# A change to a kernel

A Trainium2 kernel in raw Bass. Each change is traced through the code before it is run; then its result is given, and at the end why.

## The inputs

From the reference program:

~~~python
kernel_name = 'mk_decoder_preln_d1_seqx_r8_6490e1'
~~~

The reference program's inputs, by name, type and shape:

~~~text
x: float32 [16, 128, 256]
ctx_512: float32 [16, 128, 64]
L0_attn_Wr: float32 [256, 256]
L0_attn_br: float32 [256]
L0_attn_Wk: float32 [256, 256]
L0_attn_bk: float32 [256]
L0_attn_Wv: float32 [256, 256]
L0_attn_bv: float32 [256]
L0_attn_Wg: float32 [256, 256]
L0_attn_bg: float32 [256]
L0_attn_Wo: float32 [256, 256]
L0_attn_bo: float32 [256]
L0_attn_ln_g: float32 [256]
L0_attn_ln_b: float32 [256]
L0_attn_maa_k: float32 [256]
L0_attn_maa_v: float32 [256]
L0_attn_maa_r: float32 [256]
L0_attn_maa_g: float32 [256]
L0_attn_time_decay: float32 [32]
L0_attn_time_faaaa: float32 [32]
L0_xattn_Wq: float32 [256, 256]
L0_xattn_Wkv_expand: float32 [512, 64]
L0_xattn_Wout: float32 [256, 256]
L0_ffn_router_w: float32 [8, 256]
L0_ffn_w_gate: float32 [8, 256, 176]
L0_ffn_w_up: float32 [8, 256, 176]
L0_ffn_w_down: float32 [8, 176, 256]
L0_ffn_sw_gate: float32 [256, 704]
L0_ffn_sw_up: float32 [256, 704]
L0_ffn_sw_down: float32 [704, 256]
L0_ffn_shared_gate_w: float32 [256]
~~~

## The kernel

This version passes the check below. Parts that the changes do not touch are left out, as marked.

~~~python
from contextlib import ExitStack
import concourse.bass as bass
from concourse import mybir
F32 = mybir.dt.float32
F32R = mybir.dt.float32r
BF16 = mybir.dt.bfloat16
I32 = mybir.dt.int32
ALU = mybir.AluOpType
ACT = mybir.ActivationFunctionType
AX = mybir.AxisListType.X
P = 128
NEG = -1.0e30
def decoder_layer(nc, x, ctx_in, Wr, br, Wk, bk, Wv, bv, Wg, bg, Wo, bo, ln_g, ln_b,
                  maa_k, maa_v, maa_r, maa_g, time_decay, time_faaaa, Wq, Wkv, Wout,
                  router_w, w_gate, w_up, w_down, sw_gate, sw_up, sw_down, shared_gate_w, out):
    B, T, C = x.shape
    H = time_decay.shape[0]
    N = C // H
    L = ctx_in.shape[2]
    XH = 16
    XD = C // XH
    E, _, I = w_gate.shape
    SI = sw_gate.shape[1]
    KC = C // P
    GB = 4
    NG = B // GB
# ... lines 27 to 29 left out
    NF = NR + SI
    FB = -(-NF // P)
    FP = FB * P
# ... lines 33 to 38 left out
    with es:
# ... lines 40 to 45 left out
        def sem(name):
            return es.enter_context(nc.semaphore(name))
        ident = sb("ident", [P, P], F32)
# ... lines 49 to 57 left out
        wDl, rawD = sb_with_view("wDl", "rawD", [P, FB, C])
        wDh, rawS = sb_with_view("wDh", "rawS", [P, FB, C])
# ... lines 60 to 63 left out
        decay = sb("decay", [P, H, P], F32)
# ... lines 65 to 68 left out
        mhalf = sb("mhalf", [P, GB], F32)
# ... lines 70 to 89 left out
        A = sb("A", [P, 10240], F32)
# ... lines 91 to 93 left out
        tokx = A[:, 2048:3072].rearrange("p (b c) -> p b c", b=GB)
# ... lines 95 to 101 left out
        xnT = A[:, R2:R2 + KC * GB * (T + 1)].rearrange("p (k b t) -> p k b t", k=KC, b=GB)
# ... lines 103 to 134 left out
        S = sb("S", [P, 400], F32)
# ... lines 136 to 148 left out
        spare = S[:, 288:289]
        td = S[:, 320:320 + H]
        tf = S[:, 352:352 + H]
        dist = A[:, R2 + 3656:R2 + 3656 + P]
        v_mean = A[:, R2 + 3784:R2 + 3784 + KC * H].rearrange("p (k h) -> p k h", k=KC)
        v_sum = A[:, R2 + 3848:R2 + 3848 + KC * H].rearrange("p (k h) -> p k h", k=KC)
        b_mean = A[:, R2 + 3912:R2 + 3912 + H]
        cwD = nc.dram_tensor("cw_rows", (NG, E + 1, GT), F32, kind="Internal").ap()
        PSB = es.enter_context(nc.psum_tensor("bank", [P, 8, 512], F32))
        PS = [PSB[:, i, :] for i in range(8)]
# ... lines 159 to 177 left out
        decay_low = sem("decay_low")
        decay_high = sem("decay_high")
        bonus_made = sem("bonus_made")
        exp_table = sem("exp_table")
        f_hi = sem("f_hi")
        f_lo = [sem("f_lo_dve"), sem("f_lo_pool")]
# ... lines 184 to 187 left out
        ln_mean = [sem(f"ln_mean{s}") for s in range(3)]
        ln_var = [sem(f"ln_var{s}") for s in range(3)]
        ln_rstd = [sem(f"ln_rstd{s}") for s in range(3)]
# ... lines 191 to 198 stand in the diff
        r_ready = sem("r_ready")
        k_ready = sem("k_ready")
        v_ready = sem("v_ready")
        g_ready = sem("g_ready")
        rbd_ready = sem("rbd_ready")
        vpad_ready = sem("vpad_ready")
        s_ready = sem("s_ready")
# ... lines 206 to 250 left out
        route_ready = sem("route_ready")
        r_step = sem("r_step")
# ... lines 253 to 278 left out
        kv_raw = flatS[:, 3584:4096].rearrange("p (o d l) -> p o d l", o=4, d=2)
        rw_raw = flatS[0:E + 2, 4096:4096 + C]
# ... lines 281 to 287 stand in the diff
        RB = NR // P
        SB = SI // P
        NU = (FB - 1) * P
        FW = [(wGh, wGl, rawG, 0, FP), (wGh, wGl, rawG, 1, FP), (wUh, wUl, rawU, 0, NU), (wUh, wUl, rawU, 1, NU)]
# ... lines 292 to 305 stand in the diff
        def hidden(n):
            return slice(0, P // 2) if packed(n) else slice(0, P)
        def up_part(bank, n):
            return bank[P // 2:P, 0:HT] if packed(n) else bank[:, HT:GT]
        def split_hi(n):
            if n < 4:
                hi, lo, raw, k, width = FW[n]
                return hi[:, k, 0:width], raw[:, k, 0:width]
            if n < 7:
                j0, j1 = FD[n - 4]
                return wDh[:, j0:j1, :], rawD[:, j0:j1, :]
            return wDh[0:64, FB - 1, :], rawD[0:64, FB - 1, :]
# ... lines 318 to 322 left out
        CW_DMAS = [len(expert_rows(n % FB)) for n in range(FN)]
# ... lines 324 to 335 left out
        POINTS = ["n0", "n1", "n2", "n3", "n4", "n5"] + [f"x{b}{p}" for b in range(GB) for p in "abc"] + ["y0", "r0", "r1", "r2", "r3"]
        COUNT = dict(n0=1, n1=2, n2=2, n3=2, n4=1, n5=1, y0=2, r0=2, r1=1, r2=1, r3=1)
# ... lines 338 to 344 left out
        SPLIT_AT_END = dict(act=("y0",) + tuple(f"x{b}b" for b in range(GB)), pool=("n2", "y0") + tuple(f"x{b}b" for b in range(GB)))
        def split_late(engine, g, n):
# ... lines 347 to 353 stand in the diff
            sp.dma_start(td, time_decay.partition_broadcast(P)).then_inc(decay_in, 16)
            sp.dma_start(bvB[:], bv.partition_broadcast(P)).then_inc(bias_in, 16)
# ... lines 356 to 358 left out
            sp.dma_start(tf, time_faaaa.partition_broadcast(P)).then_inc(row_in, 16)
# ... lines 360 to 370 left out
            for w, (raw, we, ws) in enumerate(((rawG, w_gate, sw_gate), (rawU, w_up, sw_up))):
                for k in range(KC):
                    ks = slice(k * P, (k + 1) * P)
                    sp.dma_start(raw[:, k, 0:NR].rearrange("p (e i) -> p e i", e=E), we[:, ks, :].rearrange("e p i -> p e i")).then_inc(f_in[2 * w + k], 16)
                    if w == 0:
                        sp.dma_start(raw[:, k, NR:NF], ws[ks, :]).then_inc(f_in[k], 16)
                        sp.dma_start(raw[:, k, NF:FP], sw_up[ks, NU - NR:SI]).then_inc(f_in[k], 16)
                    else:
                        sp.dma_start(raw[:, k, NR:NU], ws[ks, 0:NU - NR]).then_inc(f_in[2 + k], 16)
            for n, ((j0, j1), src) in enumerate(zip(FD, (wd, wd, sw_down))):
                s0 = (j0 - (RB if j0 >= RB else 0)) * P
                sp.dma_start(rawD[:, j0:j1, :], src[s0:s0 + (j1 - j0) * P, :].rearrange("(j p) c -> p j c", p=P)).then_inc(f_in[4 + n], 16)
            sp.dma_start(rawD[0:64, FB - 1, :], sw_down[SB * P:SI, :]).then_inc(f_in[7], 16)
            def ffn_tick(f, n):
                c = f * FN + n
                if n < FN:
                    if c >= CWS:
                        sp.wait_ge(h_scaled, c - CWS + 1)
                    for a, b, e in expert_rows(n % FB):
                        hs = slice((n // FB) * HT, (n // FB + 1) * HT)
# ... lines 391 to 400 left out
            for g in range(NG):
# ... lines 402 to 408 left out
                if g + 1 < NG:
                    sp.wait_ge(vpad_ready, g * 8 + 8)
                    sp.wait_ge(y_part, g * 8 + 8)
                    sp.dma_start(tokx, x[(g + 1) * GB:(g + 2) * GB].rearrange("b t c -> t b c")).then_inc(x_in, 16)
# ... lines 413 to 434 left out
        def _(pool):
# ... lines 436 to 467 left out
            def layer_rstd(s, g):
                i = 0 if s == 0 else 1
                pool.wait_ge(ln_var[s], g + 1)
                pool.tensor_tensor(rstd[:, i, :], ve[:, i, :], mhalf[:], ALU.pow).then_inc(ln_rstd[s], 1)
            layer_rstd(0, 0)
            def zero_edge(g):
                if g:
                    pool.wait_ge(t_ready, g * 16)
                pool.memset(xnT[:, :, :, 0:1], 0.0).then_inc(edge_zero, 1)
            zero_edge(0)
            def receptance(g, u):
# ... lines 479 to 481 left out
                if u == 0:
                    pool.wait_ge(mask_cols, 1)
                    if g:
                        pool.wait_ge(xn_turned[2], g * 4)
                if u >= 2:
                    pool.wait_ge(s_ready, g * 32 + 4 * (u - 1))
                pool.tensor_tensor(rbd[:, u % 2, :, :], rT[:, m, b * T:(b + 1) * T].unsqueeze(1).to_broadcast([P, 4, T]),
                                   mcol[:].unsqueeze(2).to_broadcast([P, 4, T]), ALU.mult).then_inc(rbd_ready, 1)
            for b in range(GB):
                rows = headsel[32 * b:32 * b + 32]
# ... lines 492 to 500 left out
            def decay_cut_half(n):
                hs = slice(n * H // 2, (n + 1) * H // 2)
                pool.wait_ge(decay_exp, n + 1)
                pool.affine_select(out=decay[:, hs, :], in_=decay[:, hs, :], compare_op=ALU.is_gt, fill=0.0, base=0,
                                   pattern=[[0, H // 2], [1, P]], channel_multiplier=-1).then_inc(decay_cut, 1)
            def diagonal(n):
                hs = slice(H // 2 + n * H // 4, H // 2 + (n + 1) * H // 4)
                pool.wait_ge(decay_cut, 2)
                pool.wait_ge(bonus_made, n + 1)
                pool.tensor_tensor(decay[:, hs, :], decay[:, hs, :], bonus[:, n * H // 4:(n + 1) * H // 4, :], ALU.add).then_inc(decay_high, 1)
# ... lines 511 to 514 left out
            def low_part(f, n):
# ... lines 516 to 518 left out
                pool.tensor_tensor(hT[hr, c % 2, 1, :], hb[hr, c % 2, :], hT[hr, c % 2, 0, :].bitcast(F32),
                                   ALU.subtract).then_inc(h_lo, 1)
            def ffn_tick(f, n):
                if split_late("pool", f + 1, n):
                    low_part(f, n - 1)
                if n < FN:
# ... lines 525 to 527 left out
                    hr = hidden(n)
                    pool.tensor_tensor(hb[hr, c % 2, :], hb[hr, c % 2, :], cwb[hr, c % CWS, :], ALU.mult).then_inc(h_scaled, 1)
            def split_low(n):
# ... lines 531 to 536 stand in the diff
                        ffn_tick(g - 1, n)
                    if name in SPLIT_AT_END["pool"]:
                        low_part(g - 1, n)
                else:
                    for n in LOW_POOL_AT.get(name, ()):
                        if name == "n5":
                            pool.wait_ge(xn_ready[1], GB)
                        split_low(n)
# ... lines 545 to 550 stand in the diff
                        diagonal(1)
                if g == 0:
                    for n in range(3):
# ... lines 554 to 556 left out
                pool.tensor_tensor(res[:, g % 2], res[:, g % 2], boB[:].unsqueeze(1).to_broadcast([P, GB, C]), ALU.add).then_inc(xbo_ready, 1)
                point(g, "n0")
                pool.wait_ge(y_part, g * 8 + 8)
                for w in range(2):
                    other = slice(XD, 2 * XD) if w == 0 else slice(0, XD)
# ... lines 562 to 569 left out
                point(g, "n5")
                for b in range(GB):
                    point(g, f"x{b}a")
                    point(g, f"x{b}b")
                    for i in range(4):
                        pool.wait_ge(p_exp, g * 16 + 4 * b + i + 1)
                        e3 = weights_of(g, b)[:, i, :].rearrange("p (h t) -> p h t", h=4)
                        pool.affine_select(out=e3, in_=e3, compare_op=ALU.is_ge, fill=0.0, base=0,
                                           pattern=[[0, 4], [1, T]], channel_multiplier=-1).then_inc(p_ready, 1)
# ... lines 579 to 584 left out
                layer_rstd(2, g)
                for name in ("r0", "r1", "r2", "r3"):
                    point(g, name)
# ... lines 588 to 593 stand in the diff
                pool.wait_ge(gu_used, LAST_C + n + 1)
                pool.wait_ge(last_cwb_in[n % LAST_CW], last_cwb_landed(n))
                pool.tensor_tensor(h, h, cwb_last[hr, n % LAST_CW, :], ALU.mult).then_inc(h_scaled, 1)
            scale_last(0)
            scale_last(1)
            for n in range(FN):
# ... lines 600 to 603 left out
                pool.tensor_tensor(hT_last[hr, n % LAST_HT, 1, :], hb_last[hr, n % LAST_HB, :],
                                   hT_last[hr, n % LAST_HT, 0, :].bitcast(F32), ALU.subtract).then_inc(h_lo, 1)
        @block.scalar
        def _(act):
# ... lines 608 to 610 left out
            act.activation(td, td, ACT.Exp).then_inc(td_exp, 1)
            def take_weight(n, dst):
                act.wait_ge(w_tp, n + 1)
                act.activation(dst, PS[W_BANK[n]][:, :].rearrange("p (i o) -> p i o", i=KC), ACT.Copy).then_inc(w_taken, 1)
            take_weight(0, wA[:, 0])
            take_weight(1, wA[:, 1])
            take_weight(3, wA[:, 3])
# ... lines 618 to 624 stand in the diff
                for m in range(2) if not key else ():
                    act.wait_ge(proj_done, g * 8 + m + 1)
                    act.activation(rT[:, m, :], PS[r_bank(g, m)][:, :], ACT.Identity, bias=cols[:, BR, m:m + 1]).then_inc(r_ready, 1)
# ... lines 628 to 630 left out
            def take_g(g):
                for m in range(2):
                    act.wait_ge(proj_done, g * 8 + 6 + m + 1)
                    act.activation(gact[:, m, :], PS[4 if m == 0 else 2][:, :], ACT.Silu, bias=cols[:, BG, m:m + 1]).then_inc(g_ready, 1)
            def pad_v(g, u):
                half, b = u // 4, u % 4
                if u == 0:
                    act.wait_ge(v_ready, g * 2 + 2)
# ... lines 639 to 642 left out
                act.activation(vpad[:, u % 2, :].rearrange("p (h n) -> p h n", n=VW)[:, :, 0:N],
                               vt[:, b, half * P:(half + 1) * P].rearrange("p (h n) -> p h n", n=N), ACT.Copy).then_inc(vpad_ready, 1)
            def take_y(g, e):
# ... lines 646 to 648 left out
                act.activation(y_part_of(e), PS[4][:, 0:QT], ACT.Copy).then_inc(y_copied, 1)
                act.activation(y_sq, PS[4][:, 0:QT], ACT.Square).then_inc(y_squared, 1)
            def high_part(f, n):
# ... lines 652 to 655 left out
                act.activation(hT[hidden(n), c % 2, 0, :], hb[hidden(n), c % 2, :], ACT.Copy).then_inc(h_hi, 1)
# ... lines 657 to 670 left out
            def split_high(n):
# ... lines 672 to 674 left out
                hi, raw = split_hi(n)
                act.activation(hi, raw, ACT.Copy).then_inc(f_hi, 1)
            def point(g, name):
                if g:
                    for n in ticks_at(g, name):
                        ffn_tick(g - 1, n)
                    if name in SPLIT_AT_END["act"]:
                        if name[0] == "x":
                            act.activation(spare, mhalf[:, 0:1], ACT.Exp).then_inc(exp_table, 1)
# ... lines 684 to 709 left out
            act.activation(wK[:], PS[W_BANK[W_KV]][:, :], ACT.Copy).then_inc(w_taken, 1)
            act.wait_ge(w_tp, W_RT + 1)
            act.activation(wR[:], PS[W_BANK[W_RT]][:, 0:KC * (E + 2)].rearrange("p (k e) -> p k e", k=KC), ACT.Copy).then_inc(w_taken, 1)
            take_g(0)
            for g in range(NG):
# ... lines 715 to 728 left out
                act.activation(cT, PS[0][:, 0:HT], ACT.Copy).then_inc(cT_ready, 1)
# ... lines 730 to 741 left out
                act.wait_ge(xn_turned[1], g * 4 + 4)
                act.activation(xT1[:, 0, :], PS[1][:, :], ACT.Copy).then_inc(xT1_act, 1)
                point(g, "n5")
                for m in range(2):
                    act.wait_ge(qp_ready, g * 2 + m + 1)
                    act.activation(qT[:, m, :], PS[3 + m][:, :], ACT.Copy, scale=float(XD) ** -0.5).then_inc(q_ready, 1)
                if g == 0:
                    act.activation(spare, mhalf[:, 0:1], ACT.Exp).then_inc(exp_table, 1)
                def take_maxima(b):
                    act.wait_ge(nm_turned, g * 4 + b + 1)
                    act.activation(nmT[:], PS[score_base(g, b)].bitcast(BF16)[:, 0:P], ACT.Copy).then_inc(nmT_ready, 1)
                def exponentials(b, banks):
                    for i in banks:
# ... lines 755 to 759 left out
                        act.activation(weights_of(g, b)[:, i, :], PS[score_base(g, b) + i][:, :], ACT.Exp).then_inc(p_exp, 1)
                def first_heads(b):
# ... lines 762 to 765 left out
                    act.activation(rec, src, ACT.Copy, scale=xcol[:, 1:2]).then_inc(o_copied, 1)
                    act.activation(yT[:, :, b * T:(b + 1) * T], src.rearrange("p (m t) -> p m t", m=KC), ACT.Copy, scale=xcol[:, 0:1]).then_inc(o_copied, 1)
# ... lines 768 to 795 left out
                act.wait_ge(xn_turned[2], g * 4 + 4)
                for k in range(2):
                    act.activation(xTf[:, 0, k, :], PS[k][:, :], ACT.Copy).then_inc(xTf_hi, 1)
                point(g, "r2")
                point(g, "r3")
                if g and g + 1 < NG:
# ... lines 802 to 815 stand in the diff
                        silu_last(n)
                act.wait_ge(cw_turned, g + 1)
                act.activation(cwT, PS[cw_bank(g)][0:E + 1, :], ACT.Copy).then_inc(cwT_ready, 1)
            for n in range(3, SILU_AHEAD):
                silu_last(n)
            for n in range(FN):
# ... lines 822 to 824 left out
                act.activation(hT_last[hidden(n), n % LAST_HT, 0, :], hb_last[hidden(n), n % LAST_HB, :], ACT.Copy).then_inc(h_hi, 1)
# ... lines 826 to 828 left out
        def _(pe):
            mm = nc.tensor.matmul
            def turn_weight(n):
# ... lines 832 to 835 left out
                if n == W_KV:
                    for o in range(4):
                        last = nc.tensor.transpose(bank[:, o * P:(o + 1) * P], kv_raw[:, o].rearrange("p d l -> p (d l)"), ident[:])
                elif n == W_RT:
                    for k in range(KC):
                        last = nc.tensor.transpose(bank[:, k * (E + 2):(k + 1) * (E + 2)], rw_raw[:, k * P:(k + 1) * P],
                                                   ident[0:E + 2, 0:E + 2])
                else:
                    for i in range(KC):
                        for o in range(KC):
                            last = nc.tensor.transpose(bank[:, i * C + o * P:i * C + (o + 1) * P],
                                                       sq_raw[n][:, o, i * P:(i + 1) * P], ident[:])
                last.then_inc(w_tp, 1)
            def turn_norm(s, g, src, bank):
                for b in range(GB):
# ... lines 851 to 853 left out
                    last.then_inc(xn_turned[s], 1)
# ... lines 855 to 861 left out
            def project(g, i, parts=range(2)):
                for m in parts:
# ... lines 864 to 871 left out
                    elif n == 7:
                        pe.wait_ge(v_ready, g * 2 + 1)
                    for k in range(KC):
                        c = 2 * i + k
                        pe.wait_ge(xm_ready, g * 8 + c + 1)
                        if i == 2:
                            for b in range(2):
                                t = slice((2 * m + b) * T, (2 * m + b + 1) * T)
# ... lines 880 to 888 left out
            def gate_up(f, n):
                c, hf, j = f * FN + n, n // FB, n % FB
                js, t = slice(j * P, (j + 1) * P), slice(hf * HT, (hf + 1) * HT)
# ... lines 892 to 895 left out
                if f == NG - 1:
# ... lines 897 to 899 left out
                    elif n >= 5:
                        pe.wait_ge(gu_used, c - 4)
                elif c >= 2:
# ... lines 903 to 910 left out
            def down(f, n):
                c, hf, j = f * FN + n, n // FB, n % FB
# ... lines 913 to 918 stand in the diff
                for b in range(2):
                    t = slice(b * T, (b + 1) * T)
                    o = PS[7][:, b * C:(b + 1) * C]
                    mm(o, hi[:, t], wDh[hr, j, :], start=(j == 0 and b == 0), stop=False, skip_group_check=True)
                    mm(o, hi[:, t], wDl[hr, j, :], start=False, stop=False, skip_group_check=True)
                    last = mm(o, lo[:, t], wDh[hr, j, :], start=False, stop=j == FB - 1, skip_group_check=True)
# ... lines 925 to 934 left out
            def turn_routing(g):
                pe.wait_ge(cw_ready, g + 1)
                for b in range(GB):
                    last = nc.tensor.transpose(PS[cw_bank(g)][0:E + 1, b * T:(b + 1) * T], cw[:, b, :], ident[:])
# ... lines 939 to 944 left out
            turn_norm(0, 0, tokx, 2)
# ... lines 946 to 955 left out
            for g in range(NG):
                def scores(u):
                    m, t = u // 4, slice((u % 4) * T, (u % 4 + 1) * T)
# ... lines 959 to 966 stand in the diff
                    for i in range(4):
# ... lines 968 to 981 stand in the diff
                    b, e = u % 4, u // 2
                    if u % 2 == 0 and e:
# ... lines 984 to 986 left out
                    for j in range(4):
                        for i in range(4):
                            a = (4 * i + j) * VW - j * N
                            last = mm(PS[4][32 * i:32 * i + 32, (b % 2) * T:(b % 2 + 1) * T], vpad[:, u % 2, a:a + VW],
                                      att[:, (u % 2) * 4 + i, j * T:(j + 1) * T], start=j == 0, stop=j == 3, skip_group_check=True)
                    last.then_inc(y_part, 1)
                def variance(e):
                    m, pair = e // 2, e % 2
                    pe.wait_ge(y_squared, g * 4 + e + 1)
                    for q in range(2):
                        b = 2 * pair + q
                        last = mm(PS[4][32 * b:32 * b + 32, (2 + m) * P:(3 + m) * P], headvar[:, m, :], y_sq[:, q * T:(q + 1) * T],
# ... lines 999 to 1011 left out
                for q in range(2):
                    last = nc.tensor.transpose(PS[0][:, q * T:(q + 1) * T], cx[:, 2 * q:2 * q + 2, :].rearrange("p b l -> p (b l)"), ident[:])
# ... lines 1014 to 1016 left out
                for m in range(2):
                    for e in range(2):
                        rows = slice(L * e, L * e + L)
                        mm(PS[1 + e][:, m * HT:(m + 1) * HT], wK[rows, m * P:(m + 1) * P], cT[rows, :], start=m == 0, stop=True,
                           skip_group_check=True).then_inc(kp_ready, 1)
                for q in range(2):
                    for e in range(2):
                        rows = slice(L * e, L * e + L)
# ... lines 1025 to 1037 left out
                for m in range(2):
                    for b in range(GB):
                        rows = slice(32 * b, 32 * b + 32)
# ... lines 1041 to 1076 left out
                def query_scores(b):
# ... lines 1078 to 1091 left out
                    for m in range(2):
                        for i in range(4):
                            rows = slice(32 * i, 32 * i + 32)
# ... lines 1095 to 1100 left out
                def key_scores(b):
                    t = slice(b * T, (b + 1) * T)
                    pe.wait_ge(nmT_ready, g * 4 + b + 1)
                    for h in range(4):
                        for i in range(4):
                            rows = slice(32 * i, 32 * i + 32)
                            mm(PS[score_base(g, b) + i][:, h * T:(h + 1) * T], selc[rows, 4 * i + h:4 * i + h + 1].to_broadcast([32, P]), nmT[rows, :],
                               start=h == 0, stop=False, skip_group_check=True)
                    for h in range(4):
                        for i in range(4):
                            rows = slice(32 * i, 32 * i + 32)
# ... lines 1112 to 1168 left out
                halves = 2 if g else 3
# ... lines 1170 to 1190 left out
                for k in range(KC):
                    for z in range(2):
                        for b in range(GB):
                            last = mm(PS[0][32 * b:32 * b + E + 2, 0:P], wR[:, k, :], xTf[:, z, k, b * T:(b + 1) * T].bitcast(F32),
# ... lines 1195 to 1198 left out
                elif g + 1 < NG:
# ... lines 1200 to 1203 left out
                nc.tensor.transpose(PS[0][:, P:2 * P], lgT, ident[:]).then_inc(route_ready, 1)
                if g == 0:
                    project(1, 3, (1,))
                elif g + 1 < NG:
# ... lines 1208 to 1210 left out
                    for n in range(4):
                        gate_up(g, n)
                if g:
# ... lines 1214 to 1220 stand in the diff
                if n + AHEAD < FN:
                    gate_up(NG - 1, n + AHEAD)
                down(NG - 1, n)
        @block.vector
        def _(dve):
            tt, ts, stt = nc.vector.tensor_tensor, nc.vector.tensor_scalar, nc.vector.scalar_tensor_tensor
# ... lines 1227 to 1232 left out
            def half_means(s, g, q):
# ... lines 1234 to 1237 left out
                if q:
                    dve.wait_ge(ln_mean[s], g * 4 + GB)
                    ts(ve[:, i, :], mv[:, i, :, 1], LN_EPS, None, ALU.add).then_inc(ln_var[s], 1)
            def layer_stats(s, g, src):
# ... lines 1242 to 1248 left out
                ts(ve[:, i, :], mv[:, i, :, 1], LN_EPS, None, ALU.add).then_inc(ln_var[s], 1)
            def layer_apply(s, g, src, dst, batches=range(GB)):
                i = 0 if s == 0 else 1
                dve.wait_ge(ln_rstd[s], g + 1)
                for b in batches:
                    ts(dst[:, b, :], src[:, b, :], mv[:, i, b, 0:1], rstd[:, i, b:b + 1], ALU.subtract, ALU.mult).then_inc(xn_ready[s], 1)
            nc.vector.memset(rw_raw, 0.0).then_inc(rw_zero, 1)
            dve.wait_ge(consts, HEADVAR_MADE)
            nc.vector.tensor_reduce(mcol[:], headvar[:, 0, 0:P // N].rearrange("p (q j) -> p j q", j=4), AX, ALU.add).then_inc(head_step, 1)
            dve.wait_ge(head_step, 1)
            ts(mcol[:], mcol[:], float(N), None, ALU.mult).then_inc(mask_cols, 1)
            dve.wait_ge(mask_cols, 1)
            nc.vector.tensor_reduce(xcol[:], mcol[:].rearrange("p (w j) -> p w j", w=2), AX, ALU.add).then_inc(mask_cols, 1)
            dve.wait_ge(td_exp, 1)
            ts(td, td, 1.0e30, -1.0, ALU.min, ALU.mult).then_inc(td_neg, 1)
            dve.wait_ge(x_in, 16)
            layer_stats(0, 0, tokx)
            dve.wait_ge(bias_in, 16)
            bv_head = bvB[:].rearrange("p (h n) -> p h n", n=N)
            nc.vector.tensor_reduce(b_mean, bv_head, AX, ALU.add).then_inc(head_step, 1)
            dve.wait_ge(head_step, 2)
            ts(b_mean, b_mean, 1.0 / N, None, ALU.mult).then_inc(head_step, 1)
            layer_apply(0, 0, tokx, tokx)
# ... lines 1272 to 1283 stand in the diff
                if c < 2:
                    dve.wait_ge(xx_ready, g * 2 + c + 1)
                if c >= 4:
# ... lines 1287 to 1294 stand in the diff
                        if g == 0:
                            dve.wait_ge(head_step, 4)
                    tt(vt[:, 2 * q:2 * q + 2, :], pair(PS[2 if q == 0 else 3]), bvB[:].unsqueeze(1).to_broadcast([P, 2, C]),
                       ALU.add).then_inc(v_ready, 1)
# ... lines 1299 to 1304 left out
            nc.vector.tensor_reduce(v_sum, by_head, AX, ALU.add).then_inc(head_step, 1)
            dve.wait_ge(head_step, 5)
            ts(v_mean, v_sum, 1.0 / N, None, ALU.mult).then_inc(head_step, 1)
            dve.wait_ge(head_step, 6)
            for k in range(KC):
                ins = tt(wA[:, 2, k, :].rearrange("p (h n) -> p h n", n=N), by_head[:, k],
                         v_mean[:, k, :].unsqueeze(2).to_broadcast([P, H, N]), ALU.subtract)
            ins.then_inc(v_centred, 1)
            mixed_input(0, 4)
# ... lines 1314 to 1323 stand in the diff
                    dve.wait_ge(down_done, f * FN + (half + 1) * FB)
                    r = res[:, f % 2, 2 * half:2 * half + 2, :]
                    tt(r, pair(PS[7]), r, ALU.add).then_inc(x3_ready, 1)
                if n < FN:
# ... lines 1328 to 1330 left out
                    tt(h, h, up_part(PS[5 + c % 2], n), ALU.mult).then_inc(gu_used, 1)
            def point(g, name):
# ... lines 1333 to 1335 left out
                else:
                    for n in LOW_AT.get(name, ()):
                        dve.wait_ge(f_hi, n + 1)
                        hi, lo, raw = split_part(n, False)
                        tt(lo, raw, hi.bitcast(F32), ALU.subtract).then_inc(f_lo[0], 1)
            for g in range(NG):
                X = res[:, g % 2]
                def weigh(u, i):
                    first = 16 * (u // 4) + 4 * i
                    if g == 0 and i == 0 and u % 4 == 0:
                        dve.wait_ge(*((decay_low, H // 2) if u == 0 else (decay_high, 2)))
# ... lines 1347 to 1351 left out
                    tt(att[:, (u % 2) * 4 + i, :].rearrange("p (j t) -> p j t", j=4),
                       PS[SCORE_BANKS[(4 * u + i) % 7]][:, :].rearrange("p (j t) -> p j t", j=4),
                       decay[:, first:first + 4, :], ALU.mult).then_inc(pt_ready, 1)
# ... lines 1355 to 1395 left out
                for m in range(2):
                    dve.wait_ge(rstd_spread, g * 2 + 2)
                    y3 = ysb[:, m, :].rearrange("p (b t) -> p b t", b=GB)
                    stt(y3, y3, cols[:, LNG, m:m + 1], PSB[:, 0 if g else 4:GB if g else 8, m * P:(m + 1) * P], ALU.mult, ALU.mult).then_inc(y_normed, 1)
                for m in range(2):
                    dve.wait_ge(y_normed, g * 2 + m + 1)
                    stt(gact[:, m, :], ysb[:, m, :], cols[:, LNB, m:m + 1], gact[:, m, :], ALU.add, ALU.mult).then_inc(y_gated, 1)
# ... lines 1403 to 1406 left out
                for q in range(2):
                    dve.wait_ge(wo_ready, g * 2 + q + 1)
                    tt(X[:, 2 * q:2 * q + 2, :], pair(PS[4 if q == 0 else 0]), X[:, 2 * q:2 * q + 2, :], ALU.add).then_inc(x1_ready, 1)
# ... lines 1410 to 1415 left out
                dve.wait_ge(xn_turned[1], g * 4 + 4)
                nc.vector.tensor_copy(xT1[:, 1, :], PS[2][:, :]).then_inc(xT1_dve, 1)
                point(g, "n5")
                def maxima(b):
# ... lines 1420 to 1430 left out
                    tt(nm2[:, :, 1, :], nm4, nm2[:, :, 0, :], ALU.subtract).then_inc(nm_ready, 1)
                def attended(b):
# ... lines 1433 to 1437 left out
                    tt(yT[:, :, b * T:(b + 1) * T], PS[attend_bank(g, b)][:, 0:2 * P].rearrange("p (m t) -> p m t", m=KC),
                       rec.rearrange("p (m t) -> p m t", m=KC), ALU.mult).then_inc(yT_ready, 1)
                def second_heads(b):
                    src, y3 = PS[4][:, 2 * P:4 * P], yT[:, :, b * T:(b + 1) * T]
                    dve.wait_ge(o_copied, ((g - 1) * 4 + b) * 2 + 2)
                    stt(rec, src, xcol[:, 0:1], rec, ALU.mult, ALU.add).then_inc(sums_ready, 1)
                    stt(y3, src.rearrange("p (m t) -> p m t", m=KC), xcol[:, 1:2], y3, ALU.mult, ALU.add).then_inc(o_taken, 1)
                def normalised(b):
                    n, y3 = (g - 1) * 4 + b + 1, yT[:, :, b * T:(b + 1) * T]
# ... lines 1447 to 1452 left out
                    tt(y3, y3, rec.rearrange("p (m t) -> p m t", m=KC), ALU.mult).then_inc(yT_ready, 1)
                if g == 0:
                    maxima(0)
                    maxima(1)
                    dve.wait_ge(x_in, 16 * (g + 2))
# ... lines 1458 to 1467 stand in the diff
                    attended(2)
                    attended(3)
                    mixed_input(1, 2)
                    mixed_input(1, 3)
                else:
                    for b in range(GB):
# ... lines 1474 to 1478 left out
                        elif g + 1 < NG:
                            dve.wait_ge(x_in, 16 * (g + 2))
                            layer_stats(0, g + 1, tokx)
                        point(g, f"x{b}c")
                        if b in (1, 2) and g + 1 < NG:
                            layer_apply(0, g + 1, tokx, tokx, range(2 * b - 2, 2 * b))
# ... lines 1485 to 1492 left out
                for q in range(2):
                    dve.wait_ge(wout_ready, g * 2 + q + 1)
                    tt(X[:, 2 * q:2 * q + 2, :], pair(PS[q]), X[:, 2 * q:2 * q + 2, :], ALU.add).then_inc(x2_ready, 1)
# ... lines 1496 to 1503 left out
                elif g + 1 < NG:
                    mixed_input(g + 1, 0)
                layer_apply(2, g, X, tok2)
# ... lines 1507 to 1514 left out
                for k in range(2):
                    dve.wait_ge(xTf_hi, g * 2 + k + 1)
                    tt(xTf[:, 1, k, :], PS[k][:, :], xTf[:, 0, k, :].bitcast(F32), ALU.subtract).then_inc(xTf_lo, 1)
# ... lines 1518 to 1523 left out
                def step(ins):
                    steps[0] += 1
                    ins.then_inc(r_step, 1)
                    dve.wait_ge(r_step, g * R_STEPS + steps[0])
# ... lines 1528 to 1533 stand in the diff
                for o, src, m in ((r_o1, logits, 0), (r_o2, r_l2, 2)):
                    step(nc.vector.tensor_reduce(r_m[:, m, :], src, AX, ALU.max))
                    step(tt(r_a, src, over(r_m[:, m, :], E), ALU.is_equal))
                    step(tt(r_a, r_a, revb, ALU.mult))
                    step(nc.vector.tensor_reduce(r_m[:, m + 1, :], r_a, AX, ALU.max))
                    step(tt(o, r_a, over(r_m[:, m + 1, :], E), ALU.is_equal))
                    if m == 0:
                        step(stt(r_l2, r_o1, -3.0e38, logits, ALU.mult, ALU.add))
# ... lines 1542 to 1548 stand in the diff
                step(nc.vector.reciprocal(r_w, r_d))
                step(tt(r_z[:, :, 0], r_e[:, :, 0], r_w[:, :, 0], ALU.mult))
                step(tt(r_o1, r_o1, over(r_w[:, :, 0], E), ALU.mult))
                step(tt(r_o2, r_o2, over(r_z[:, :, 0], E), ALU.mult))
                step(tt(cw[:, :, 0:E], r_o1, r_o2, ALU.add))
                assert steps[0] == R_STEPS, steps[0]
                nc.vector.tensor_copy(cw[:, :, E:E + 1], r_w[:, :, 1:2]).then_inc(cw_ready, 1)
            def product_last(n):
                dve.wait_ge(silu_done, LAST_C + n + 1)
                h = hb_last[hidden(n), n % LAST_HB, :]
                tt(h, h, up_part(PS[LAST_BANKS[n % 5]], n), ALU.mult).then_inc(gu_used, 1)
            def residual_last(half):
                dve.wait_ge(down_done, LAST_C + (half + 1) * FB)
                r = res[:, (NG - 1) % 2, 2 * half:2 * half + 2, :]
                tt(r, pair(PS[7]), r, ALU.add).then_inc(x3_ready, 1)
            for n in range(FN):
                product_last(n)
                if n == FB - 1 + AHEAD:
# ... lines 1567 to 1589 left out
~~~

## The check

Each version is built for the chip and then run in the instruction-level simulator with its race detector on. The run must end, and the outputs must be finite and agree with the reference within bounds. A version can fail by a data race, a semaphore race, a deadlock, NaN or inf, wrong values, a read of memory that it has not written, or a refusal by the build. The simulator fills memory that was never written with NaN and refuses most reads of bytes that still belong to an earlier tile.

## Change 1, to the kernel above

~~~diff
--- before.py
+++ after.py
@@ -191,8 +191,8 @@
         xn_ready = [sem(f"xn_ready{s}") for s in range(3)]
         xn_turned = [sem(f"xn_turned{s}") for s in range(3)]
         edge_zero = sem("edge_zero")
-        xnT_act = sem("xnT_act")
-        xnT_dve = sem("xnT_dve")
+        xnT_first = sem("xnT_first")
+        xnT_second = sem("xnT_second")
         xx_ready = sem("xx_ready")
         xm_ready = sem("xm_ready")
         proj_done = sem("proj_done")
@@ -281,7 +281,7 @@
         W_BANK = [0, 1, 5, 6, 7, 0, 1, 6, 7]
         W_SINCE = {W_Q: 0, W_OUT: 1, W_KV: 3, W_RT: W_O}
         W_EARLY = 4
-        SCORE_BANKS = [0, 1, 2, 3, 5, 6, 7]
+        SCORE_BANKS = [0, 1, 5, 6, 7, 3, 2]
         def taken_by_act(n):
             return n + 1 if n < W_V else n
         wd = w_down.rearrange("e i h -> (e i) h")
@@ -292,14 +292,9 @@
         FD = [(0, 6), (6, RB), (RB, RB + SB)]
         NFW = len(FW) + len(FD) + 1
         def split_part(n, pool_side):
-            if n < 4:
-                hi, lo, raw, k, width = FW[n]
-                w = slice(FCUT, width) if pool_side else slice(0, FCUT)
-                return hi[:, k, w], lo[:, k, w], raw[:, k, w]
-            if n < 7:
-                w = slice(*FD[n - 4])
-                return wDh[:, w, :], wDl[:, w, :], rawD[:, w, :]
-            return wDh[0:64, FB - 1, :], wDl[0:64, FB - 1, :], rawD[0:64, FB - 1, :]
+            hi, lo, raw, k, width = FW[n]
+            w = slice(FCUT, width) if pool_side else slice(0, FCUT)
+            return hi[:, k, w], lo[:, k, w], raw[:, k, w]
         FCUT = 2 * NF // 3
         def packed(n):
             return n % FB == FB - 1
@@ -347,7 +342,8 @@
             return 1 <= n <= FN and not any(n - 1 == ticks_at(g, p)[-1] for p in SPLIT_AT_END[engine])
         HIGH_AT = dict(n1=(3, 4), n2=(5, 6, 7))
         LOW_AT = dict(n5=(1, 2, 3), x0a=(0,))
-        LOW_POOL_AT = dict(n5=(3, 4, 5), x3c=(6, 7))
+        LOW_POOL_AT = dict(n5=(3,))
+        DOWN_PIECES = [(j, min(j + 2, FB - 1)) for j in range(0, FB - 1, 2)] + [(FB - 1, FB)]
         @block.sync
         def _(sp):
             sp.dma_start(tokx, x[0:GB].rearrange("b t c -> t b c")).then_inc(x_in, 16)
@@ -531,6 +527,11 @@
                 pool.wait_ge(f_hi, n + 1)
                 hi, lo, raw = split_part(n, True)
                 pool.tensor_tensor(lo, raw, hi.bitcast(F32), ALU.subtract).then_inc(f_lo[1], 1)
+            def split_down(n):
+                pool.wait_ge(f_hi, NFW)
+                j0, j1 = DOWN_PIECES[n]
+                rows = slice(0, 64) if j1 == FB else slice(0, P)
+                pool.tensor_tensor(wDl[rows, j0:j1, :], rawD[rows, j0:j1, :], wDh[rows, j0:j1, :].bitcast(F32), ALU.subtract).then_inc(f_lo[1], 1)
             def point(g, name):
                 if g:
                     for n in ticks_at(g, name):
@@ -545,6 +546,8 @@
             for g in range(NG):
                 for u in range(2, 8):
                     receptance(g, u)
+                    if g == 1:
+                        split_down(u + 1)
                     if g == 0 and u == 2:
                         diagonal(0)
                     elif g == 0 and u == 3:
@@ -588,6 +591,9 @@
                 if g + 1 < NG:
                     receptance(g + 1, 0)
                     receptance(g + 1, 1)
+                    if g == 0:
+                        for n in range(3):
+                            split_down(n)
             def scale_last(n):
                 hr = hidden(n)
                 h = hb_last[hr, n % LAST_HB, :]
@@ -618,7 +624,9 @@
             def mixed_input(g):
                 act.wait_ge(xn_turned[0], g * 4 + 4)
                 act.wait_ge(edge_zero, g + 1)
-                act.activation(xnT[:, 0, :, 1:T + 1], PS[2][:, :].rearrange("p (b t) -> p b t", b=GB), ACT.Copy).then_inc(xnT_act, 1)
+                act.activation(xnT[:, 0, :, 1:T + 1], PS[2][:, :].rearrange("p (b t) -> p b t", b=GB), ACT.Copy).then_inc(xnT_first, 1)
+                if g == 1:
+                    act.activation(xnT[:, 1, :, 1:T + 1], PS[3][:, :].rearrange("p (b t) -> p b t", b=GB), ACT.Copy).then_inc(xnT_second, 1)
             def take_rk(g, key):
                 if g == 0 and not key:
                     act.wait_ge(row_in, 16 * 8)
@@ -802,14 +810,11 @@
                     take_rk(g + 1, 0)
                 act.wait_ge(route_made, g + 1)
                 act.activation(lgT, PS[0][:, 0:P], ACT.Copy).then_inc(route_copied, 1)
-                if g == 0:
-                    take_g(1)
-                    act.activation(spare, mhalf[:, 0:1], ACT.Exp).then_inc(exp_table, 1)
-                elif g + 1 < NG:
+                if g and g + 1 < NG:
                     take_rk(g + 1, 1)
                 act.wait_ge(r_step, g * R_STEPS + R_EXP)
                 act.activation(r_e[:], r_z[:], ACT.Exp).then_inc(r_exp, 1)
-                if g and g + 1 < NG:
+                if g + 1 < NG:
                     take_g(g + 1)
                 if g == NG - 1:
                     for n in range(3):
@@ -913,6 +918,8 @@
                 if j == 0 and c:
                     pe.wait_ge(x3_ready, f * 2 + hf)
                 pe.wait_ge(h_lo, c + 1)
+                if c == 0:
+                    pe.wait_ge(f_lo[1], len(FW) + len(DOWN_PIECES))
                 h2 = hT[:, c % 2] if f < NG - 1 else hT_last[:, n % LAST_HT]
                 hr = hidden(n)
                 hi, lo = h2[hr, 0, :], h2[hr, 1, :]
@@ -959,8 +966,6 @@
                     if u == 0:
                         if g == 0:
                             pe.wait_ge(w_taken, taken_by_act(8))
-                        pe.wait_ge(g_ready, g * 2 + 2)
-                        pe.wait_ge(v_ready, g * 2 + 2)
                     if u == 0 or u == 4:
                         pe.wait_ge(k_ready, g * 2 + m + 1)
                     pe.wait_ge(rbd_ready, g * 8 + u + 1)
@@ -968,14 +973,18 @@
                         n = 4 * u + i
                         if n >= 7:
                             pe.wait_ge(pt_ready, g * 32 + n - 6)
-                        elif n == 4 and g >= 2:
+                        elif n == 2 and g >= 2:
                             pe.wait_ge(gu_used, (g - 1) * FN)
-                        elif n == 5 and g:
+                        elif n == 3 and g:
                             if g == 1:
                                 turn_routing(0)
                             pe.wait_ge(cwT_ready, g)
-                        elif n == 6 and g >= 2:
+                        elif n == 4 and g >= 2:
                             pe.wait_ge(x3_ready, (g - 1) * 2)
+                        elif n == 5:
+                            pe.wait_ge(v_ready, g * 2 + 2)
+                        elif n == 6:
+                            pe.wait_ge(g_ready, g * 2 + 2)
                         rows = slice(32 * i, 32 * i + 32)
                         mm(PS[SCORE_BANKS[n % 7]][:, :], kT[rows, m, t], rbd[rows, u % 2, :, :], start=True, stop=True).then_inc(s_ready, 1)
                 def mixed(u):
@@ -1214,7 +1223,7 @@
                     turn_routing(g)
                 else:
                     pe.wait_ge(f_lo[0], len(FW))
-                    pe.wait_ge(f_lo[1], NFW)
+                    pe.wait_ge(f_lo[1], len(FW))
             for n in range(4, AHEAD):
                 gate_up(NG - 1, n)
             for n in range(FN):
@@ -1272,12 +1281,13 @@
             dve.wait_ge(head_step, 3)
             tt(bv_head, bv_head, b_mean.unsqueeze(2).to_broadcast([P, H, N]), ALU.subtract).then_inc(head_step, 1)
             def input_differences(g):
-                dve.wait_ge(xn_turned[0], g * 4 + 4)
-                dve.wait_ge(edge_zero, g + 1)
-                nc.vector.tensor_copy(xnT[:, 1, :, 1:T + 1], PS[3][:, :].rearrange("p (b t) -> p b t", b=GB)).then_inc(xnT_dve, 1)
-                dve.wait_ge(xnT_act, g + 1)
+                if g != 1:
+                    dve.wait_ge(xn_turned[0], g * 4 + 4)
+                    dve.wait_ge(edge_zero, g + 1)
+                    nc.vector.tensor_copy(xnT[:, 1, :, 1:T + 1], PS[3][:, :].rearrange("p (b t) -> p b t", b=GB)).then_inc(xnT_second, 1)
+                dve.wait_ge(xnT_first, g + 1)
                 tt(XX[:, 0], xnT[:, 0, :, 0:T], xnT[:, 0, :, 1:T + 1], ALU.subtract).then_inc(xx_ready, 1)
-                dve.wait_ge(xnT_dve, g + 1)
+                dve.wait_ge(xnT_second, g + 1)
                 tt(XX[:, 1], xnT[:, 1, :, 0:T], xnT[:, 1, :, 1:T + 1], ALU.subtract).then_inc(xx_ready, 1)
             def mixed_input(g, c):
                 i, k = c // 2, c % 2
@@ -1287,8 +1297,8 @@
                     dve.wait_ge(proj_done, g * 8 + 2 * (i - 2) + 2)
                 stt(xm[:, c % 4, :].rearrange("p (b t) -> p b t", b=GB), XX[:, k], cols[:, MR + i, k:k + 1],
                     xnT[:, k, :, 1:T + 1], ALU.mult, ALU.add).then_inc(xm_ready, 1)
-            def take_v(g):
-                for q in range(2):
+            def take_v(g, halves=range(2)):
+                for q in halves:
                     dve.wait_ge(proj_done, g * 8 + 4 + q + 1)
                     if q == 0:
                         dve.wait_ge(xm_ready, g * 8 + 8)
@@ -1314,10 +1324,15 @@
             mixed_input(0, 5)
             mixed_input(0, 6)
             mixed_input(0, 7)
-            take_v(0)
+            def low_bonus(h0, h1):
+                for h in range(h0, h1):
+                    stt(decay[:, h, :], ident[:], tf[:, h:h + 1], decay[:, h, :], ALU.mult, ALU.add).then_inc(decay_low, 1)
             dve.wait_ge(decay_cut, 1)
-            for h in range(H // 2):
-                stt(decay[:, h, :], ident[:], tf[:, h:h + 1], decay[:, h, :], ALU.mult, ALU.add).then_inc(decay_low, 1)
+            low_bonus(0, 1)
+            take_v(0, (0,))
+            low_bonus(1, 4)
+            take_v(0, (1,))
+            low_bonus(4, H // 2)
             def ffn_tick(f, n):
                 if n - 2 in (FB - 1, FN - 1):
                     half = (n - 2) // FB
@@ -1458,10 +1473,10 @@
                     layer_stats(0, g + 1, tokx)
                     point(g, "x0a")
                     attended(0)
+                    layer_apply(0, 1, tokx, tokx)
                     attended(1)
                     maxima(2)
                     maxima(3)
-                    layer_apply(0, 1, tokx, tokx)
                     input_differences(1)
                     mixed_input(1, 0)
                     mixed_input(1, 1)
@@ -1528,6 +1543,8 @@
                 def over(a, n):
                     return a.unsqueeze(2).to_broadcast([P, GB, n])
                 revb = rev[:].unsqueeze(1).to_broadcast([P, GB, E])
+                if g == 0:
+                    take_v(1)
                 dve.wait_ge(route_ready, g + 1)
                 step(nc.vector.tensor_copy(lg, PS[0][:, P:2 * P].rearrange("p (b e) -> p b e", b=GB)[:, :, 0:E + 2]))
                 logits = lg[:, :, 0:E]
@@ -1542,7 +1559,7 @@
                 step(tt(r_z[:, :, 0], r_m[:, 2, :], r_m[:, 0, :], ALU.subtract))
                 step(ts(r_z[:, :, 1], lg[:, :, E], -1.0, None, ALU.mult))
                 assert steps[0] == R_EXP
-                if g + 1 < NG:
+                if g and g + 1 < NG:
                     take_v(g + 1)
                 dve.wait_ge(r_exp, g + 1)
                 step(ts(r_d, r_e, 1.0, None, ALU.add))
~~~

### Trace

1. Hunks in order.
- `xnT_act`/`xnT_dve` are renamed `xnT_first`/`xnT_second`.
- `SCORE_BANKS` becomes `[0, 1, 5, 6, 7, 3, 2]`.
- `split_part` keeps only n < 4. `LOW_POOL_AT` shrinks and `DOWN_PIECES` appears.
- Pool gains `split_down`, writing `wDl` and incrementing `f_lo[1]`: three calls at the end of g = 0, the rest in g = 1.
- ACT `mixed_input(1)` also copies `PS[3]` into `xnT[:, 1]`.
- ACT `take_g(1)` moves behind the `r_e` exponential, and one dummy Exp on `spare` goes.
- `down` waits on `f_lo[1]` at c == 0.
- `scores` defers `g_ready` and `v_ready` to n = 6 and n = 5 and renumbers three waits.
- The PE end-of-g0 wait on `f_lo[1]` drops from `NFW` to `len(FW)`.
- DVE `input_differences(1)` loses its copy, `take_v` gets halves, and `low_bonus` is interleaved.
- `layer_apply(0, 1, ...)` moves up, and `take_v(1)` moves ahead of the `route_ready` wait.

2. Renames and the copy. For g = 0 the DVE increments `xnT_second` to 1; for g = 1 ACT increments it to 2; for later g the DVE does again. The DVE waits g+1 before each `XX[:, 1]`. For the second increment, the DVE has passed the wait for 1 before it raises `xx_ready` to 2. ACT's g = 1 copy sits behind `xn_turned[0] >= 8` and `edge_zero >= 2`, the same pair the DVE waited for. A PSUM source and an SBUF output are legal on ScalarE. The names agree everywhere printed.

3. Does `split_down` cover every piece? `FD` ends at `RB + SB`, and the 64-row tail is `FB-1`. The pieces are pairs up to `FB-1` plus one tail. The calls are n = 0, 1, 2 and then u+1 for u = 2..7, so 3..8: nine calls. `DOWN_PIECES` must therefore have nine entries, eight pairs and a tail, giving FB = 16 or 17. The line that sets `NR` is left out. An index past the list would fail at once at build, and too few calls would leave the PE waiting; the printed lines give no sign of either.

4. Counts on `f_lo[1]`. The four `FW` parts come first (three in g = 0 plus `LOW_POOL_AT` n5 = 3). The PE waits `len(FW)` = 4 at the end of g = 0, and 4 + pieces at the first `down`. Could that `down` stand ahead of what the Pool needs? Each `split_down` in g = 1 follows `receptance(1, u)`, which waits `s_ready >= 32 + 4*(u-1)`, at most 56. Those are score matmuls of u <= 5. If that `down` were placed among those scores the PE would block, but the `POINTS` where ticks run start at `n0`, and Pool's `point(g, "n0")` comes after its receptance loop. The pieces wait for `f_hi >= NFW`, of which ACT's `HIGH_AT` n1 and n2 in g = 0 supply the last five. No cycle appears.

5. `split_down` operands: `wDl`, `rawD` and `wDh`, all SBUF, on GpSimd, with rows 0:64 or 0:P. `rawD` is the view sharing storage with `wDl` by its declaration, so the subtraction is element for element in place, as the removed `split_part` was. Legal.

6. `low_bonus` split. 1 + 3 + (H/2-4) = H/2 increments of `decay_low`; `weigh` waits `H // 2`. Each call writes a different head. `take_v(0, (0,))` keeps its waits, and `proj_done` 5 does not need `decay_cut`. `layer_apply(0, 1)` moves ahead of `attended(1)`: `layer_stats(0, 1)` and the Pool rstd precede it, and `point`/`attended(0)` touch other buffers. It closes on `dve.wait_ge(ln_rstd[s], g + 1)`.

7. Score bank map. n = 2 writes bank 5 behind `gu_used`; n = 3 bank 6 behind `cwT_ready`; n = 4 bank 7 behind `x3_ready`; n = 5 bank 3 behind `v_ready`, since `take_v` q = 1 reads `PS[3]`; n = 6 bank 2 behind `g_ready`, since `take_g` m = 1 reads `PS[2]`. The direct readers match. `cw_bank` is left out, but the wait travelled with bank 6.

8. The removed waits may have carried more. At u = 0, n = 0 writes `PS[0]`. Who last read bank 0 before group 1? The router: the PE transposes into `PS[0][:, P:2 * P]` and increments `route_ready`; the DVE then runs `step(nc.vector.tensor_copy(lg, PS[0][:, P:2 * P]...))`. In the old code `take_v(1)` came after all R_EXP steps, so `v_ready >= 3` in `project(1, 3, (1,))`, and `v_ready >= 4` before n = 0, both implied the lg copy was finished.

9. New g = 0 tail on the DVE: `take_v(1)` raises `v_ready` to 4, then `route_ready >= 1` is awaited, then lg is read from bank 0. On the PE: transpose with `route_ready`, `project(1, 3, (1,))` waiting `v_ready >= 3` (true before the lg copy), then `f_lo[0] >= 4` and `f_lo[1] >= 4`, both met earlier, then scores of g = 1. The printed u = 0 waits are `k_ready >= 3` and `rbd_ready >= 9`.

10. Does either cover the lg copy? ACT's `if g and g + 1 < NG: take_rk(g + 1, 1)` skips g = 0, so the keys of group 1 are taken elsewhere, before or without the R_EXP wait. `rbd_ready` 9 comes from Pool `receptance(1, 0)`, whose printed waits are `mask_cols` and `xn_turned[2] >= 4`, ahead of routing. Its hidden waits can only plausibly concern `rT`. `turn_routing(0)` waits on `cw_ready`, which would cover it, but at n = 3, after bank 0 was written at n = 0. `g_ready` 4 now follows `r_step >= R_EXP`, yet it is awaited only at n = 6. So `mm(PS[SCORE_BANKS[0]]...)` and the DVE read of `PS[0]` have no printed edge.

11. For g >= 1, `take_v(g+1)` still follows the steps and the last v half is needed for the n == 7 projection, so that tail keeps its edge. The hole is only between groups 0 and 1. The Trainium skill's PSUM page makes a TensorE write and a VectorE read of one bank and quadrant at once a collision, whatever the columns.

12. `take_v(1)` moved early: its `proj_done` 13 and 14 precede the last projection, which follows the route transpose on the PE, so no hang. The dummy Exp removal drops one `exp_table` increment; no printed line waits on it.

13. Ranking: the lost edge on bank 0 between the lg copy and the first score matmul of group 1 comes first. Unseen PE lines 1000 to 1011 or the hidden receptance waits might close it, but nothing printed does. Next is the `DOWN_PIECES` count. The forecast is a data race on PSUM bank 0.

Verdict before the run: it fails with a data race (chance of passing: 27 in 100).

### Result

The version failed with a data race.

~~~text
PsumBankConflict: PSUM bank conflict (core 0): DVE READ(bank) and the earlier PE WRITE(bank) both use PSUM bank 0, partitions 0-31, and nothing orders them: the earlier instruction is PE instruction #689 and engine DVE is only synchronized with PE instructions through #686.
Prior Instruction I-3807 :  PE Matmult wait:S[rbd_ready]>=9 out=[dt.float32@bank_set:[[4096, 128], [1, 512]]] in=[dt.float32@A_set+5120:[[10240, 32], [1, 512]], dt.float32@A_set+1024:[[10240, 32], [1, 128]]] start_tensor_calc=True stop_tensor_calc=True tile_size=(32, 128) tile_position=(0, 0)  update:S[s_ready]++1
Current Instruction I-8766 : DVE TensorCopy wait:S[route_ready]>=1 out=[dt.float32@S_set:[[400, 128], [1, 40]]] in=[dt.float32@bank_set+128:[[4096, 128], [32, 4], [1, 10]]]  update:S[r_step]++1
~~~

## Trying a fix

Steps 8 to 10 found it. I-3807 is the `rbd_ready` >= 9 score matmul into `PS[0]`; I-8766 is the `route_ready` >= 1 copy into `lg`, whose completion raises `r_step` to 1. The PE needs that count before group 1's scores, and its group 0 tail already holds waits.

~~~diff
--- before.py
+++ after.py
@@ -1225,4 +1225,5 @@
                     pe.wait_ge(f_lo[0], len(FW))
                     pe.wait_ge(f_lo[1], len(FW))
+                    pe.wait_ge(r_step, 1)
             for n in range(4, AHEAD):
                 gate_up(NG - 1, n)
~~~

The first `r_step` increment belongs to the `lg` copy, so the PE cannot write bank 0 for group 1 before that read ends. The copy needs `route_ready` and `take_v(1)`, both fed by earlier PE work, so no cycle arises; later `r_step` increments follow the counted one on the DVE. The remaining risk is another edge that the removed `g_ready` and `v_ready` waits carried, perhaps for a key half taken by ACT in left-out lines. Chance of passing: 82 in 100.

The patched version failed with a data race.

~~~text
PsumBankConflict: PSUM bank conflict (core 0): PE WRITE(bank) and the earlier DVE READ(bank) both use PSUM bank 5, partitions 0-31, and nothing orders them: the earlier instruction is DVE instruction #241 and engine PE is only synchronized with DVE instructions through #238. Two engines may not access one 2048-byte PSUM bank within the same 32-partition quadrant at the same time, reads included and whether or not their bytes overlap (here partitions 0-127 on DVE and 0-127 on PE): the bank is one single-ported RAM per partition and the hardware does not arbitrate. On trn2 the NEFF runs to completion and NRT reports TRAINIUM_NC_ERROR_TYPE_PSUM_COLLISION (NRT_EXEC_COMPLETED_WITH_ERR, code 1004), a colliding read can return corrupted data and a colliding Activation or DVE write is mostly dropped; measured for every pairing of a PE write, an Activation read or write and a DVE read or write in one block, clean across quadrants and across banks. Order the two with a semaphore wait, or put them on different banks. (neuron-cc's scheduler fences such pairs, in a pass concourse does not run; Ti
~~~

### A second try, on top of the first

The first cause and its patch stand: the bank 0 conflict is gone and a second fault of the change shows, on bank 5, where the DVE read #241 came first and the PE is synchronized only through #238. The message is cut before it prints the instructions. The new `SCORE_BANKS` sends n = 28, 29, 30, 31 to banks 0, 1, 5, 6; the old list sent the last two to 2 and 3. If #238 is `weigh` of n = 27, #241 is that of n = 30, the last read of bank 5. The writer is likely `gate_up(0, 0)` at the first tick, before `mixed(7)`: the up product reads `PS[5 + c % 2]`, and the printed branch covers only c >= 2. Later groups likewise wait on `gu_used`, not on `weigh`. A wait for all 32 `pt_ready` counts of group f + 1 covers banks 5 and 6 and keeps the new map.

~~~diff
--- before.py
+++ after.py
@@ -893,4 +893,6 @@
                 return mm(out_ap, wl, xh, start=False, stop=stop, skip_group_check=skip)
             def gate_up(f, n):
+                if n == 0 and f < NG - 1:
+                    pe.wait_ge(pt_ready, (f + 2) * 32)
                 c, hf, j = f * FN + n, n // FB, n % FB
                 js, t = slice(j * P, (j + 1) * P), slice(hf * HT, (hf + 1) * HT)
~~~

Layer f is ticked in group f + 1, whose last `pt_ready` count is (f + 2) * 32, so its first gate matmul now follows the last reads of banks 5 and 6. The last layer starts after all scores and is left out. The DVE read for n = 30 preceded the writer, so `scores(7)` had been issued, and `weigh` should need nothing from `mixed(7)`. A deadlock would follow if it did; another hidden edge on ACT or in later groups remains possible. Chance of passing: 77 in 100.

The patched version passed the check.

The pass bears out both waits: `r_step` >= 1 for bank 0, and the `pt_ready` wait for bank 5, where the pair likely was `weigh` against `gate_up`; the patched version was not run on a chip. That the writer was `gate_up(0, 0)`, that it stands before `mixed(7)`, and that later groups wait on `gu_used` alone rested on left-out lines. The score map stays. What is given up is the overlap of a layer's first gate matmul with the last `weigh` reads. The wait for later groups was not tested alone.

## Why change 1 failed

Two engines may not access one PSUM bank and quadrant at once, and the message and the Trainium skill's PSUM page both say so. Bank 0 was protected by `take_v(1)` standing after `assert steps[0] == R_EXP`: `v_ready` then implied that routing step 1, the `lg` copy, was done.

The same rule decides the second fault. The old `SCORE_BANKS` used banks 5, 6 and 7 last at n = 25, 26 and 27, so a wait for 28 `pt_ready` counts, likely in `mixed(6)`, was enough before the first tick. The new order leaves banks 5 and 6 to n = 30 and 31, whose reads such a wait does not cover.

On a chip (not run) such an overlap can raise `PSUM_COLLISION`, and a late copy would read scores as logits.

The trace in hindsight. The forecast was right. Steps 8 to 10 decided it.

Step 11 is false in "the last v half is needed for the n == 7 projection": the line waits `v_ready, g * 2 + 1`, the first half. That still follows the steps for later groups, so its edge stands. Its "The hole is only between groups 0 and 1" holds for the `lg` copy alone. Step 6 says that `layer_apply` closes on the `ln_rstd` wait; the printed function opens with it, which changes nothing in the forecast.

Step 7 checked only the first use of banks 5, 6, 7, 3 and 2, n = 2 to 6. The last uses moved as well, those of banks 5 and 6 to n = 30 and 31, and the second message came from there.

Steps 3, 4 and 9 leaned on left-out lines, as for FB and the early `f_lo` counts. The first result settles the doubt about the hidden receptance waits: they give no edge. The patched version keeps `DOWN_PIECES` unchanged and passes, so the count was no fault.

To carry over. When a consumer block such as `take_v(1)` is moved ahead of a PSUM read on the same engine, check whether its semaphore also told the PE that this read was done, and find another wait before the next write to that bank. When a rotation such as `SCORE_BANKS` is reordered, check the last use of each bank against the next writer, as well as the first.
